# A change to a kernel

A Trainium2 kernel in raw Bass. Each change is traced through the code before it is run; then its result is given, and at the end why.

## The inputs

From the reference program:

~~~python
kernel_name = 'mk_metaformer_d4_conv_nchw256_r4_b543c5'
~~~

The reference program's inputs, by name, type and shape:

~~~text
x: float32 [8, 64, 32, 32]
L0_conv_bn_gamma: float32 [64]
L0_conv_bn_beta: float32 [64]
L0_conv_wk: float32 [64, 64]
L0_conv_bk: float32 [64]
L0_conv_wq: float32 [64, 64]
L0_conv_bq: float32 [64]
L0_conv_wv: float32 [64, 64]
L0_conv_bv: float32 [64]
L0_conv_w_fc1: float32 [2, 2]
L0_conv_b_fc1: float32 [2]
L0_conv_w_fc2: float32 [2, 2]
L0_conv_b_fc2: float32 [2]
L0_conv_w_se: float32 [2]
L0_conv_b_se: float32 []
L0_conv_w_rep: float32 [64, 64]
L0_conv_b_rep: float32 [64]
L0_ffn_gate_w: float32 [64, 16]
L0_ffn_gate_b: float32 [16]
L0_ffn_w1: float32 [16, 64, 128]
L0_ffn_w2: float32 [16, 64, 128]
L0_ffn_w3: float32 [16, 128, 64]
L1_conv_w1: float32 [16, 64]
L1_conv_w2: float32 [64, 16]
L1_conv_w_exp: float32 [8, 16]
L1_conv_weight: float32 [8, 64, 64, 3, 3]
L1_ffn_Wg: float32 [64, 8]
L1_ffn_bg: float32 [8]
L1_ffn_W1: float32 [8, 64, 256]
L1_ffn_b1: float32 [8, 256]
L1_ffn_W2: float32 [8, 256, 64]
L1_ffn_b2: float32 [8, 64]
L2_conv_conv_w: float32 [16, 64]
L2_conv_conv_b: float32 [16]
L2_conv_conv_k_w: float32 []
L2_conv_conv_k_b: float32 []
L2_conv_conv_k2_w: float32 []
L2_conv_conv_k2_b: float32 []
L2_conv_conv_kernel_w: float32 [25]
L2_conv_conv_kernel_b: float32 [25]
L2_conv_conv_kernel2_w: float32 [9]
L2_conv_conv_kernel2_b: float32 [9]
L2_conv_fuse_w: float32 [32, 16]
L2_conv_fuse_b: float32 [32]
L2_conv_adap_b: float32 [16]
L2_conv_atrous_b: float32 [16]
L2_ffn_Wg: float32 [64, 8]
L2_ffn_bg: float32 [8]
L2_ffn_W1: float32 [8, 64, 256]
L2_ffn_b1: float32 [8, 256]
L2_ffn_W2: float32 [8, 256, 64]
L2_ffn_b2: float32 [8, 64]
L3_conv_offset_w: float32 [18, 64, 3, 3]
L3_conv_offset_b: float32 [18]
L3_conv_deform_w: float32 [64, 64, 3, 3]
L3_conv_gn_gamma: float32 [64]
L3_conv_gn_beta: float32 [64]
L3_ffn_gate_w: float32 [64, 16]
L3_ffn_gate_b: float32 [16]
L3_ffn_w1: float32 [16, 64, 128]
L3_ffn_w2: float32 [16, 64, 128]
L3_ffn_w3: float32 [16, 128, 64]
~~~

## The kernel

This version passes the check below. Parts that the changes do not touch are left out, as marked.

~~~python
from contextlib import ExitStack
import numpy as np
import concourse.bass as bass
from concourse import mybir
ALU = mybir.AluOpType
ACT = mybir.ActivationFunctionType
F32 = mybir.dt.float32
F32R = mybir.dt.float32r
AX = mybir.AxisListType
P = 128
B, C, H, W = 8, 64, 32, 32
HALVES = 2
IMAGES = B // HALVES
PIX = H * W
N = IMAGES * PIX
TILES = N // P
BANK = 512
HEADS = 2
HK = C // HEADS
# ... lines 20 to 22 left out
        self.experts, self.hidden = experts, hidden
SWIGLU = Mixture(experts=16, hidden=128)
GELU = Mixture(experts=8, hidden=256)
CHUNK = BANK
CHUNKS = N // CHUNK
# ... lines 28 to 30 left out
def spread(ap, axis, count):
# ... lines 32 to 34 left out
def layer_norm(k, turn, eps, loads, router=None, stats=None):
    nc, x, xn = k.nc, k.x, k.xn
    WIDE = LN_TILES * P
    STEPS = N // WIDE
    ROWS = LN_TILES * HALVES
    t = turn * STEPS
    s, g = k.ln, k.gt
    with ExitStack() as ctx:
        def sb(name, shape):
            return ctx.enter_context(nc.sbuf_tensor(f"ln{turn}_{name}", shape, F32))
        def ps(name, shape):
            return ctx.enter_context(nc.psum_tensor(f"ln{turn}_{name}", shape, F32))
# ... lines 47 to 52 left out
        if router:
            top_two, w, tokens = router
# ... lines 55 to 57 left out
        def _(sp):
# ... lines 59 to 61 left out
            for to, source, semaphore in loads:
                sp.dma_start(to, source).then_inc(semaphore, 16)
# ... lines 64 to 71 left out
        def _(pe):
# ... lines 73 to 89 left out
            def scales(i):
                pe.wait_ge(s.scale, t + i + 1)
                if i >= 2:
                    pe.wait_ge(s.normed, t + i - 1)
                for q in range(LN_TILES):
                    last = pe.matmul(wide[:, i % 2, q * P:(q + 1) * P], k.rows[:, q * P:(q + 1) * P],
                                     scale[:, i % 2, :], start=True, stop=True)
                last.then_inc(s.wide, 1)
            def route(i):
                if i == 0:
                    pe.wait_ge(w.loaded, w.all)
                pe.wait_ge(s.normed, t + i + 1)
                for q in range(i * LN_TILES, (i + 1) * LN_TILES):
                    last = pe.matmul(raw[:, q, :], xn[:, q * P:(q + 1) * P], w.router[:], start=True, stop=True)
                last.then_inc(g.logits, 1)
            if turn == 0:
# ... lines 106 to 112 stand in the diff
                act.wait_ge(s.mean, t + i + 1)
                act.copy(xn[:, cols(i)], mean[:, i % 2, :]).then_inc(s.centred, 1)
                if i >= 2:
                    act.wait_ge(s.var, t + i - 1)
                act.activation(square[:, i % 2, :], mean[:, i % 2, :], ACT.Square).then_inc(s.squared, 1)
            def deviations(i):
                act.wait_ge(s.var, t + i + 1)
                if i >= 2:
                    act.wait_ge(s.scale, t + i - 1)
                act.activation(dev[:, i % 2, :], var[:, i % 2, 0:P], ACT.Sqrt,
                               bias=k.eps[eps][0:ROWS]).then_inc(s.dev, 1)
            def highs(i):
                act.wait_ge(s.normed, t + i + 1)
                act.copy(tokens[0][:, cols(i)], xn[:, cols(i)]).then_inc(g.high, 1)
            staggered(squares, deviations, *([highs] if router else []))
        if router:
            @block.gpsimd
            def _(pool):
                size = w.first.shape[1]
                pieces = [slice(i * size // STEPS, (i + 1) * size // STEPS) for i in range(STEPS)]
                pool.wait_ge(w.loaded, w.all)
                for i in range(STEPS):
                    pool.tensor_copy(w.high[:, pieces[i]], w.first[:, pieces[i]]).then_inc(g.w_high, 1)
# ... lines 136 to 143 left out
        def _(dve):
# ... lines 145 to 160 left out
            elif stats:
                def statistics(i):
                    dve.wait_ge(s.normed, t + i + 1)
                    ins = dve.bn_stats(stats[:, i, :], xn[:, cols(i)])
                    if i == STEPS - 1:
                        ins.then_inc(k.bn.stats, 1)
# ... lines 167 to 170 left out
class TopTwo:
    STEPS = 17
    def __init__(self, k, ctx, m):
        def sb(name, shape):
            return ctx.enter_context(k.nc.sbuf_tensor(f"gt{k.mixtures}_{name}", shape, F32))
        self.k, self.experts = k, m.experts
# ... lines 177 to 182 left out
    def done(self, dve, ins):
        self.step += 1
        ins.then_inc(self.k.gt.step, 1)
        dve.wait_ge(self.k.gt.step, self.step)
    def pick(self, dve, i):
        k, E, T = self.k, self.experts, self.tiles
# ... lines 189 to 194 left out
        self.done(dve, dve.tensor_tensor(hot[:], rank[:], spread(place[:], 2, E), ALU.is_equal))
# ... lines 196 to 203 left out
    def gates(self, dve):
        k, E, T, small = self.k, self.experts, self.tiles, self.small
        dve.wait_ge(k.gt.exp, k.mixtures + 1)
        self.done(dve, dve.tensor_scalar(small[:, 2, :], small[:, 1, :], 1.0, None, ALU.add))
        self.done(dve, dve.reciprocal(small[:, 3, :], small[:, 2, :]))
        self.done(dve, dve.tensor_tensor(small[:, 2, :], small[:, 1, :], small[:, 3, :], ALU.mult))
        self.done(dve, dve.tensor_tensor(self.equal[:], self.one_hot[0][:], spread(small[:, 3, :], 2, E), ALU.mult))
        self.done(dve, dve.tensor_tensor(self.rank[:], self.one_hot[1][:], spread(small[:, 2, :], 2, E), ALU.mult))
        self.done(dve, dve.tensor_tensor(k.gate[:, 0:T * E].rearrange("p (t e) -> p t e", e=E), self.equal[:],
                                         self.rank[:], ALU.add))
        assert self.step == (k.mixtures + 1) * self.STEPS
def half(h):
# ... lines 216 to 221 stand in the diff
        self.k, self.E, self.s = k, E, k.mx
        self.spread = ctx.enter_context(k.nc.sbuf_tensor(name + "gates", [P, self.SLOTS, CHUNK], F32))
# ... lines 224 to 229 stand in the diff
                                self.own[:, i * CHUNK_TILES + q, :], self.k.identity[:])
        last.then_inc(self.s.turned.semaphore, 1)
    def keep(self, act, i, turned):
        self.s.turned.wait(act, i + 1)
        act.copy(self.rows[:, chunk(i)], turned[0:HALVES * self.E, :]).then_inc(self.s.rows.semaphore, 1)
# ... lines 235 to 259 stand in the diff
                self.store(sp, i - 1)
        if last_layer:
            self.store(sp, CHUNKS - 1)
            sp.wait_ge(k.stored, 16 * HALVES * CHUNKS)
    def store(self, sp, i):
        k = self.k
        self.s.added.wait(sp, self.E * (i + 1))
        j, at = i * CHUNK // PIX, i * CHUNK % PIX
        for h in range(HALVES):
            sp.dma_start(k.out[h * IMAGES + j, :, at:at + CHUNK], k.x[half(h), chunk(i)]).then_inc(k.stored, 16)
# ... lines 270 to 283 stand in the diff
    nc, x, s = k.nc, k.x, k.mx
    E = SWIGLU.experts
    SECOND, HIDDEN, OUT, GATED = 2, 2, 2, 3
    STEPS = CHUNKS * E
    name = f"mx{k.mixtures}_"
    weights = (w.high, w.low)
    def sb(n, shape):
        return ctx.enter_context(nc.sbuf_tensor(name + n, shape, F32))
    def ps(n, shape):
        return ctx.enter_context(nc.psum_tensor(name + n, shape, F32))
    hidden, gated = sb("hidden", [P, HIDDEN, HALVES, CHUNK]), sb("gated", [P, GATED, CHUNK])
    first, second = ps("first", [P, HALVES, CHUNK]), ps("second", [P, SECOND, HALVES, CHUNK])
    out = ps("out", [P, OUT, CHUNK])
    gates = Gates(k, ctx, E, name)
    block = ctx.enter_context(nc.Block())
    TURN_AT = 2
    def slot(n):
        i, e = n // E, n % E
        turns = min(CHUNKS - 1, i + (1 if e > TURN_AT else 0))
        return (n + turns + 1) % OUT
    def turn_slot(i):
        return 0 if i == 0 else (slot((i - 1) * E + TURN_AT) + 1) % OUT
    @block.tensor
    def _(pe):
        def first_layer(n):
# ... lines 309 to 321 stand in the diff
            s.hidden.wait(pe, n + 1)
            if n == 0:
                s.rows.wait(pe, 1)
            if n >= 2:
                s.gated.wait(pe, n - 1 if e != TURN_AT + 1 or i + 1 >= CHUNKS else n)
            if e == TURN_AT + 2 and i + 1 < CHUNKS:
                s.rows.wait(pe, i + 2)
            for h in range(HALVES):
                last = pe.matmul(out[half(h), slot(n), :], w.second[:, e * C:(e + 1) * C],
                                 hidden[:, n % HIDDEN, h, :], start=True, stop=True)
            last.then_inc(s.third.semaphore, 1)
        pe.wait_ge(k.gt.step, (k.mixtures + 1) * TopTwo.STEPS)
        gates.turn(pe, 0, out[:, turn_slot(0), :])
        for n in range(STEPS):
            first_layer(n)
            second_layer(n)
            if n >= 1:
                third_layer(n - 1)
                if (n - 1) % E == TURN_AT and (n - 1) // E + 1 < CHUNKS:
                    s.gated.wait(pe, n - 1)
                    gates.turn(pe, (n - 1) // E + 1, out[:, turn_slot((n - 1) // E + 1), :])
        third_layer(STEPS - 1)
    @block.scalar
    def _(act):
        top_two.exponential(act)
        gates.keep(act, 0, out[:, turn_slot(0), :])
        for n in range(STEPS):
            s.first.wait(act, n + 1)
            if n >= HIDDEN:
                s.third.wait(act, n - HIDDEN + 1)
            act.activation(hidden[:, n % HIDDEN], first[:], ACT.Silu).then_inc(s.act.semaphore, 1)
# ... lines 353 to 355 left out
    def _(dve):
        def multiply(n):
            s.act.wait(dve, n + 1)
            s.second.wait(dve, n + 1)
            own = hidden[:, n % HIDDEN]
            dve.tensor_tensor(own, second[:, n % SECOND], own, ALU.mult).then_inc(s.hidden.semaphore, 1)
        def gate(n):
            s.third.wait(dve, n + 1)
            gates.wait(dve, n)
            if n >= GATED:
                s.added.wait(dve, n - GATED + 1)
            dve.tensor_tensor(gated[:, n % GATED, :], out[:, slot(n), :], gates.spread[:, n % gates.SLOTS, :],
                              ALU.mult).then_inc(s.gated.semaphore, 1)
        for i in range(2):
            top_two.pick(dve, i)
        top_two.gates(dve)
        for n in range(STEPS):
            multiply(n)
            if n >= 1:
                gate(n - 1)
# ... lines 376 to 382 stand in the diff
            place = x[:, chunk(n // E)]
            pool.tensor_tensor(place, place, gated[:, n % GATED, :], ALU.add).then_inc(s.added.semaphore, 1)
    @block.sync
    def _(sp):
        gates.serve(sp, last_layer)
    gates.count()
    for signal, count in ((s.first, STEPS), (s.act, STEPS), (s.second, STEPS), (s.hidden, STEPS), (s.third, STEPS)):
        signal.base += count
def mixture_gelu(k, ctx, w, tokens, top_two, last_layer):
# ... lines 392 to 398 stand in the diff
    def sb(n, shape):
        return ctx.enter_context(nc.sbuf_tensor(name + n, shape, F32))
# ... lines 401 to 467 stand in the diff
            e = n % E
            s.third.wait(dve, n + 1)
# ... lines 470 to 476 stand in the diff
            top_two.pick(dve, i)
        top_two.gates(dve)
        for n in range(STEPS):
# ... lines 480 to 486 stand in the diff
            place = x[:, chunk(n // E)]
            pool.tensor_tensor(place, place, gated[:, n % GATED, :], ALU.add).then_inc(s.added.semaphore, 1)
    @block.sync
    def _(sp):
        gates.serve(sp, last_layer)
    gates.count()
    for signal, count in ((s.first, STEPS * F), (s.act, STEPS * F), (s.third, STEPS)):
        signal.base += count
def conv0(k, layer, turn):
    nc, x, xn, s = k.nc, k.x, k.xn, k.c0
    QUADS = HALVES * HEADS
    GROUP = 4
    GROUPS = TILES // GROUP
    with ExitStack() as ctx:
        def sb(name, shape):
            return ctx.enter_context(nc.sbuf_tensor("c0_" + name, shape, F32))
        wk, wqv, cols = sb("wk", [P, P]), sb("wqv", [P, 2 * P]), sb("cols", [P, 5])
        bqv, wrep, fc = sb("bqv", [P, 2 * P]), sb("wrep", [HK, HEADS * C]), sb("fc", [1, 14])
        halves, quads, heads = sb("halves", [P, P]), sb("quads", [P, QUADS]), sb("heads", [P, P])
        gamma, beta, bk, b_rep, b_se = (cols[:, i:i + 1] for i in range(5))
        loads = layer_loads(k, [(wk, "c0_wk"), (wqv, "c0_wqv"), (cols, "c0_cols"), (wrep, "c0_wrep"), (fc, "c0_fc"),
# ... lines 508 to 519 left out
        context, rows = sb("context", [P, IMAGES, HK]), sb("rows", [P, IMAGES])
# ... lines 521 to 524 left out
        ps = ctx.enter_context(nc.psum_tensor("c0_ps", [P, 8, BANK], F32))
# ... lines 526 to 530 left out
        def _(pe):
# ... lines 532 to 544 left out
            for g in range(2 * GROUPS):
# ... lines 546 to 549 left out
                if g >= 2:
                    pe.wait_ge(s.turned, g - 1)
# ... lines 552 to 556 left out
                if g == GROUPS + 1:
                    pe.wait_ge(s.turned, GROUPS)
                    pe.wait_ge(s.key, N // BANK)
# ... lines 560 to 588 left out
            pe.wait_ge(s.turned, 2 * GROUPS)
# ... lines 590 to 601 left out
        def _(act):
# ... lines 603 to 614 left out
            for g in range(2 * GROUPS):
# ... lines 616 to 618 left out
                act.copy(to, ps[:, 6 + g % 2, :]).then_inc(s.turned, 1)
# ... lines 620 to 622 left out
        def _(dve):
            step = [0]
            def done(ins):
                step[0] += 1
                ins.then_inc(s.step, 1)
# ... lines 628 to 633 left out
            for g in range(GROUPS):
                dve.wait_ge(s.qv_ps, g + 1)
                b = 2 + 2 * (g % 2)
                dve.tensor_tensor(qv[:, g * GROUP:(g + 1) * GROUP, :],
                                  ps[:, b:b + 2, :].rearrange("p b (t c) -> p (b t) c", t=2),
                                  spread(bqv[:], 1, GROUP), ALU.add).then_inc(s.qv, 1)
# ... lines 640 to 656 left out
            dve.tensor_reduce(rows[:], context[:], AX.X, ALU.add).then_inc(s.small, 1)
# ... lines 658 to 661 left out
            for i, (wo, bo) in enumerate(((0, 4), (6, 10))):
# ... lines 663 to 668 left out
                ins = dve.tensor_tensor(tiny[:, 4 if i else 6, 0:16].rearrange("p (t m) -> p t m", m=HEADS),
# ... lines 670 to 674 left out
                else:
                    ins.then_inc(s.sigmoid, 1)
# ... lines 677 to 682 left out
            dve.tensor_copy(gate_row[:].rearrange("p (t c) -> p t c", c=HK),
                            spread(tiny[:, 1, 0:16], 2, HK)).then_inc(s.small, 1)
# ... lines 685 to 702 left out
def batch_norm(k, stats, halves, gamma, beta):
    nc, xn, s = k.nc, k.xn, k.bn
    with ExitStack() as ctx:
        own = ctx.enter_context(nc.sbuf_tensor("bn_own", [P, 4], F32))
        both = ctx.enter_context(nc.sbuf_tensor("bn_both", [P, 8], F32))
        ps = ctx.enter_context(nc.psum_tensor("bn_ps", [P, 2], F32))
        block = ctx.enter_context(nc.Block())
        @block.tensor
        def _(pe):
            pe.wait_ge(s.own, 1)
            pe.wait_ge(k.fetched_sem, k.fetched)
            pe.matmul(ps[:], halves[:], own[:, 0:2], start=True, stop=True).then_inc(s.both, 1)
# ... lines 715 to 720 left out
        def _(dve):
            step = [0]
            def done(ins):
                step[0] += 1
                ins.then_inc(s.step, 1)
# ... lines 726 to 729 left out
            dve.scalar_tensor_tensor(out=own[:, 1:2], in0=own[:, 2:3], scalar=own[:, 2:3], in1=own[:, 3:4],
                                     op0=ALU.mult, op1=ALU.add).then_inc(s.own, 1)
# ... lines 732 to 741 left out
def conv1(k, layer, turn):
    nc, x, xn, s = k.nc, k.x, k.xn, k.c1
    EXPERTS, RED, POOL, TAPS = 8, 16, 4, 9
# ... lines 745 to 749 left out
    RING = 4
    with ExitStack() as ctx:
        def sb(name, shape):
            return ctx.enter_context(nc.sbuf_tensor("c1_" + name, shape, F32))
        w1, w2, average = sb("w1", [P, HALVES * RED]), sb("w2", [HALVES * RED, P]), sb("average", [P, P])
        wexp, weight = sb("wexp", [P, EXPERTS * CELLS]), sb("weight", [P, EXPERTS, KERNEL])
        loads = layer_loads(k, [(average, "average"), (w1, "c1_w1"), (w2, "c1_w2"), (weight, "c1_weight")],
# ... lines 757 to 766 left out
        ps = ctx.enter_context(nc.psum_tensor("c1_ps", [P, RING, BANK], F32))
        tiny = ctx.enter_context(nc.psum_tensor("c1_tiny", [P, BANK], F32))
# ... lines 769 to 806 left out
        def _(dve):
            step = [0]
            def done(ins):
                step[0] += 1
                ins.then_inc(s.step, 1)
# ... lines 812 to 845 left out
def conv2(k, layer, turn):
    nc, x, xn, s = k.nc, k.x, k.xn, k.c2
    K, TAPS, A, ATAPS = 5, 25, 3, 9
# ... lines 849 to 851 left out
    with ExitStack() as ctx:
        def sb(name, shape):
            return ctx.enter_context(nc.sbuf_tensor("c2_" + name, shape, F32))
        w, cols = sb("w", [P, Q]), sb("cols", [P, 4])
        row = sb("row", [P, 2 * TAPS + 2 * ATAPS + 4])
        fuse = sb("fuse", [P, 2, P])
        conv_b, adap_b, atrous_b, fuse_b = (cols[:, i:i + 1] for i in range(4))
        loads = layer_loads(k, [(w, "c2_w"), (cols, "c2_cols"), (fuse, "c2_fuse")], [(row, "c2_row")])
# ... lines 860 to 924 left out
        def _(dve):
            step = [0]
            def done(ins):
                step[0] += 1
                ins.then_inc(s.step, 1)
# ... lines 930 to 943 left out
            for t in range(TAPS):
                view = f[:, t // K:t // K + H, t % K:t % K + W]
                if t == 0:
                    ins = dve.tensor_scalar(near[:], view, taps[:, 0:1], adap_b, ALU.mult, ALU.add)
                else:
                    dve.wait_ge(s.near, t)
                    ins = dve.scalar_tensor_tensor(out=near[:], in0=view, scalar=taps[:, t:t + 1], in1=near[:],
                                                   op0=ALU.mult, op1=ALU.add)
                ins.then_inc(s.near, 1)
# ... lines 953 to 958 left out
TAPS = 9
TILE_ROWS = P // W
# ... lines 961 to 963 left out
TAP_GROUP = 3
def conv3(k, layer, turn):
# ... lines 966 to 969 left out
    with ExitStack() as ctx:
        def sb(name, shape, dt=F32):
            return ctx.enter_context(nc.sbuf_tensor("c3_" + name, shape, dt))
        w_off, cols = sb("w_off", [P, TAPS, 4 * TAPS]), sb("cols", [P, 3])
        w_deform = sb("w_deform", [P, TAPS // TAP_GROUP, HALVES * TAP_GROUP * C])
        base, ints, pairs = sb("base", [P, 4 * TAPS]), sb("ints", [P, 2 * H + TILE_ROWS]), sb("pairs", [P, P])
        loads = layer_loads(k, [(w_off, "c3_w_off"), (cols, "c3_cols"), (w_deform, "c3_w_deform"), (base, "c3_base"),
# ... lines 977 to 992 left out
def start_at_one(k, semaphores):
    with ExitStack() as ctx:
        block = ctx.enter_context(k.nc.Block())
        @block.sync
        def _(sp):
            for semaphore in semaphores:
                sp.sem_inc(semaphore, 1)
def offsets(k, PAD, HALF, w_off, off_b, coords, flag):
    nc, xn, s = k.nc, k.xn, k.c3
    ROWS = 4 * TAPS
    LOW_ROW = 64
    PER_BANK = 8
    with ExitStack() as ctx:
        high, low = (ctx.enter_context(nc.sbuf_tensor(f"c3_padded_{n}", [P, IMAGES, PAD, PAD], F32R))
                     for n in ("high", "low"))
        w_parts = ctx.enter_context(nc.sbuf_tensor("c3_w_parts", [P, TAPS, LOW_ROW + ROWS], F32R))
        off = ctx.enter_context(nc.sbuf_tensor("c3_off", [ROWS, N], F32))
        reach = ctx.enter_context(nc.sbuf_tensor("c3_reach", [P, 4], F32))
        most = ctx.enter_context(nc.sbuf_tensor("c3_most", [1, 4], F32))
        ps = ctx.enter_context(nc.psum_tensor("c3_off_ps", [P, 2, BANK], F32))
        turned = ctx.enter_context(nc.psum_tensor("c3_turned", [P, 4, BANK], F32))
# ... lines 1014 to 1036 left out
        def _(pe):
# ... lines 1038 to 1049 left out
            for t in range(TILES):
# ... lines 1051 to 1053 left out
                if t % PER_BANK == PER_BANK - 1:
                    last.then_inc(s.turned, 1)
# ... lines 1056 to 1058 left out
        def _(dve):
            step = [0]
            def done(ins):
                step[0] += 1
                ins.then_inc(s.step, 1)
# ... lines 1064 to 1072 left out
            for c in range(N // BANK):
                dve.wait_ge(s.off_high, c + 1)
                own = off[:, c * BANK:(c + 1) * BANK]
                dve.tensor_tensor(own, own, ps[LOW_ROW:LOW_ROW + ROWS, c % 2, :], ALU.add).then_inc(s.off, 1)
            dve.wait_ge(s.turned, TILES // PER_BANK)
            rows = coords[:].rearrange("p t (n c) -> p t n c", c=2)[:, :, :, 0]
# ... lines 1079 to 1090 left out
def sample_near(k, w_deform, coords, base, ints, y):
# ... lines 1092 to 1094 left out
    ROWS = 2 * TILE_ROWS
    EDGE = REACH + 1
    BANKS, SLOTS, RING = 4, 4, 3
    ITEMS, SUBS, UNITS = TILES * HALVES, TILES * G, IMAGES * XTILES * G
    with ExitStack() as ctx:
        def sb(nm, shape, dt=F32):
            return ctx.enter_context(nc.sbuf_tensor(f"c3_near_{nm}", shape, dt))
        def ps(nm, shape):
            return ctx.enter_context(nc.psum_tensor(f"c3_near_{nm}", shape, F32))
# ... lines 1104 to 1107 left out
        weights = sb("weights", [P, SLOTS, TAP_GROUP, ROWS * W])
        matrix = sb("matrix", [P, HALVES, TAPS, 4, P])
        turned, values_ps = ps("turned", [P, BANKS, BANK]), ps("values_ps", [P, HALVES, BANK])
# ... lines 1111 to 1123 left out
        def _(pe):
# ... lines 1125 to 1135 left out
            def turn(n):
                ty = place_of(n)[1]
                pe.wait_ge(s.weights, HALVES * (n + 1))
                for t in range(TAP_GROUP):
                    c = n * TAP_GROUP + t
                    if c >= BANKS:
                        pe.wait_ge(s.matrix, c - BANKS + 1)
                    for h in range(HALVES):
                        for q in range(2):
                            at = (2 * h + (q if ty % 2 == 0 else 1 - q)) * P
                            last = pe.transpose(turned[:, c % BANKS, at:at + P],
                                                weights[:, (HALVES * n + h) % SLOTS, t, q * P:(q + 1) * P],
                                                k.identity[:])
                    last.then_inc(s.turned, 1)
            def multiply(j, q, g):
# ... lines 1151 to 1156 left out
                for t in range(TAP_GROUP):
# ... lines 1158 to 1160 left out
                    slot = 2 * (q % 2)
# ... lines 1162 to 1193 left out
        def _(act):
            def size(i):
                act.wait_ge(s.dist, i + 1)
                act.activation(dist[:, i % SLOTS], dist[:, i % SLOTS], ACT.Abs).then_inc(s.size, 1)
# ... lines 1198 to 1203 left out
            def keep(n):
                j, ty, g = place_of(n)
                if ty >= 1:
                    act.wait_ge(s.used, product(j, ty - 1, g) + 1)
                elif j >= 1:
                    act.wait_ge(s.used, product(j - 1, QTILES - 1, g) + 1)
                for t in range(TAP_GROUP):
                    c = n * TAP_GROUP + t
                    act.wait_ge(s.turned, c + 1)
                    own = matrix[:, :, g * TAP_GROUP + t, 1:3, :] if ty % 2 == 0 else matrix[:, :, g * TAP_GROUP + t, 0:4:3, :]
                    act.copy(own, turned[:, c % BANKS, :].rearrange("p (h b c) -> p h b c", h=HALVES,
                                                                    c=P)).then_inc(s.matrix, 1)
# ... lines 1216 to 1227 left out
        def _(pool):
            pool.wait_ge(s.position, 1)
            for i in range(ITEMS):
                tile, h = i // HALVES, i % HALVES
                if i >= SLOTS:
                    pool.wait_ge(s.hats, i - SLOTS + 1)
                own = position[:, tile, h * 2 * TAPS:(h + 1) * 2 * TAPS].rearrange("p (t c) -> p t c", c=2)
# ... lines 1235 to 1237 left out
                pool.tensor_tensor(dist[:, i % SLOTS, :, W:W + ROWS], spread(own[:, :, 0], 2, ROWS),
                                   spread(ints[:, start:start + ROWS], 1, TAPS), ALU.subtract).then_inc(s.dist, 1)
        @block.vector
        def _(dve):
            def hat(i):
                dve.wait_ge(s.size, i + 1)
                if i >= SLOTS:
                    dve.wait_ge(s.weights, HALVES * G * (i // HALVES - 1))
                dve.tensor_scalar(hats[:, i % SLOTS], dist[:, i % SLOTS], 1.0, 1.0,
                                  ALU.min, ALU.subtract).then_inc(s.hats, 1)
            def weigh(n, h):
                i, g = n // G * HALVES + h, n % G
                u = HALVES * n + h
                own = hats[:, i % SLOTS, g * TAP_GROUP:(g + 1) * TAP_GROUP, :]
                dve.wait_ge(s.hats, i + 1)
                if n >= 2:
                    dve.wait_ge(s.turned, TAP_GROUP * (n - 1))
                dve.tensor_tensor(weights[:, u % SLOTS].rearrange("p t (r c) -> p t r c", c=W),
                                  spread(own[:, :, W:W + ROWS], 3, W), spread(own[:, :, 0:W], 2, ROWS),
                                  ALU.mult).then_inc(s.weights, 1)
            def keep(j, b):
                dve.wait_ge(s.used, product(j, QTILES // 2 * (b + 1), G - 1) + 1)
                dve.tensor_copy(y[:, j * PIX + b * BANK:j * PIX + (b + 1) * BANK], acc[:, b, :]).then_inc(s.kept, 1)
            dve.tensor_tensor(position[:], coords[:], spread(base[:], 1, TILES), ALU.add).then_inc(s.position, 1)
# ... lines 1262 to 1280 left out
def sample_rest(k, blocks, w_deform, coords, base, ints, y, flag):
    nc, xn, s, name = k.nc, k.xn, k.c3_rest, "rest"
    items = [(ty, h, q0, q1) for ty in range(QTILES) for h in range(HALVES) for q0, q1 in blocks[ty]]
    first = [i == 0 or items[i - 1][:2] != it[:2] for i, it in enumerate(items)]
    last_of = [i + 1 == len(items) or items[i + 1][:2] != it[:2] for i, it in enumerate(items)]
    G = TAPS // TAP_GROUP
    ITEMS, STEPS, SUMS, VALUES = len(items), len(items) * G, HALVES * QTILES, XTILES * G
    VCOLS = TAP_GROUP * C
    RMAX = max(q1 - q0 + 1 for _, _, q0, q1 in items) * TILE_ROWS
    EDGE = REACH + 1
    assert ITEMS % 2 == 0 and STEPS % 2 == 0
    with ExitStack() as ctx:
        def sb(nm, shape, dt=F32):
            return ctx.enter_context(nc.sbuf_tensor(f"c3_{name}_{nm}", shape, dt))
# ... lines 1295 to 1299 left out
        weights = sb("weights", [P, 2, TAP_GROUP, RMAX * W])
        matrix = sb("matrix", [P, 2, TAP_GROUP, RMAX * W])
        turned = ctx.enter_context(nc.psum_tensor(f"c3_{name}_turned", [P, 2, TAP_GROUP, BANK], F32))
# ... lines 1303 to 1312 left out
        def _(pe):
# ... lines 1314 to 1322 left out
            def turn(j, n):
                q0, q1 = items[n // G][2:]
                pe.wait_ge(s.weights, 1 + j * STEPS + n + 1)
                pe.wait_ge(s.matrix, 1 + j * STEPS + max(n - 1, 0))
                for t in range(TAP_GROUP):
                    for q in range(q1 - q0 + 1):
                        last = pe.transpose(turned[:, n % 2, t, q * P:(q + 1) * P],
                                            weights[:, n % 2, t, q * P:(q + 1) * P], k.identity[:])
                last.then_inc(s.turned, 1)
# ... lines 1332 to 1356 left out
        def _(act):
            def body(j):
# ... lines 1359 to 1363 left out
                for n in range(STEPS):
                    q0, q1 = items[n // G][2:]
                    width = (q1 - q0 + 1) * P
                    act.wait_ge(s.turned, 1 + j * STEPS + n + 1)
                    act.wait_ge(s.used, 1 + j * STEPS + max(n - 1, 0))
                    act.copy(matrix[:, n % 2, :, 0:width], turned[:, n % 2, :, 0:width]).then_inc(s.matrix, 1)
            run(act, body)
        @block.gpsimd
        def _(pool):
            def body(j):
                pool.wait_ge(s.position, 1 + j + 1)
                for i, (ty, h, q0, q1) in enumerate(items):
                    pool.wait_ge(s.hats, 1 + j * ITEMS + max(i - 1, 0))
                    own = position[:, ty, h * 2 * TAPS:(h + 1) * 2 * TAPS].rearrange("p (t c) -> p t c", c=2)
                    rows = (q1 - q0 + 1) * TILE_ROWS
# ... lines 1379 to 1386 left out
        def _(dve):
            def body(j):
# ... lines 1389 to 1391 left out
                def negate(i):
                    dve.wait_ge(s.dist, 1 + j * ITEMS + i + 1)
                    dve.wait_ge(s.weights, 1 + j * STEPS + G * max(i - 1, 0))
                    own = dist[:, i % 2, :, 0:used(i)]
# ... lines 1396 to 1401 left out
                def weigh(n):
                    i, g = n // G, n % G
                    rows = used(i) - W
                    own = hats[:, i % 2, g * TAP_GROUP:(g + 1) * TAP_GROUP, :]
                    dve.wait_ge(s.hatted, 1 + j * ITEMS + i + 1)
                    dve.wait_ge(s.turned, 1 + j * STEPS + max(n - 1, 0))
                    dve.tensor_tensor(
                        weights[:, n % 2, :, 0:rows * W].rearrange("p t (r c) -> p t r c", c=W),
                        spread(own[:, :, W:W + rows], 3, W), spread(own[:, :, 0:W], 2, rows),
                        ALU.mult).then_inc(s.weights, 1)
                def keep(i):
                    ty, h = items[i][:2]
                    dve.wait_ge(s.used, 1 + j * STEPS + (i + 1) * G)
                    place = y[half(h), bass.ds(j * PIX + ty * P, P)]
                    source = sum_ps[half(h), (ty * HALVES + h) % 2, 0:P]
                    dve.tensor_tensor(place, place, source, ALU.add).then_inc(s.summed, 1)
# ... lines 1418 to 1421 left out
                dve.tensor_tensor(position[:], coords[:, bass.ds(j * QTILES, QTILES), :],
                                  spread(base[:], 1, QTILES), ALU.add).then_inc(s.position, 1)
# ... lines 1424 to 1439 left out
def group_norm(k, y, pairs, gamma, beta):
    nc, x, s = k.nc, k.x, k.c3
    STATS = PIX // BANK
    with ExitStack() as ctx:
        def sb(name, shape):
            return ctx.enter_context(nc.sbuf_tensor("gn_" + name, shape, F32))
        stats, own = sb("stats", [P, IMAGES * STATS, 6]), sb("own", [P, IMAGES, 4])
# ... lines 1447 to 1450 left out
        def _(pe):
            pe.wait_ge(s.own, 1)
            pe.matmul(mean_ps[:], pairs[:], own[:, :, 0:2], start=True, stop=True).then_inc(s.group, 1)
# ... lines 1454 to 1462 left out
        def _(dve):
            step = [k.c3_steps]
            def done(ins):
                step[0] += 1
                ins.then_inc(s.gn_step, 1)
# ... lines 1468 to 1476 left out
            dve.tensor_tensor(own[:, :, 1], own[:, :, 1], own[:, :, 3], ALU.add).then_inc(s.own, 1)
# ... lines 1478 to 1490 left out
def load_image(k, sp, j):
    for h in range(HALVES):
        sp.dma_start(k.x[h * C:(h + 1) * C, j * PIX:(j + 1) * PIX],
                     k.ins["x"][h * IMAGES + j]).then_inc(k.image_loaded[j], 16)
def load_first(k):
    nc = k.nc
    with ExitStack() as ctx:
        block = ctx.enter_context(nc.Block())
        @block.sync
        def _(sp):
            sp.dma_start(k.centring[:], k.ins["centring"]).then_inc(k.constants, 16)
            load_image(k, sp, 0)
            for to, name in ((k.shifted, "shifted"), (k.rows, "rows")):
                sp.dma_start(to[:], k.ins[name]).then_inc(k.constants, 16)
# ... lines 1505 to 1509 left out
def store_image(k, sp, j):
    for h in range(HALVES):
        sp.dma_start(k.out[h * IMAGES + j], k.x[h * C:(h + 1) * C, j * PIX:(j + 1) * PIX]).then_inc(k.stored, 16)
def layer_loads(k, copies, rows):
    k.fetched += 16 * (len(copies) + len(rows))
    loads = [(to[:], k.ins[name], k.fetched_sem) for to, name in copies]
    loads += [(to[:], k.ins[name].partition_broadcast(P), k.fetched_sem) for to, name in rows]
    return loads + pending_loads(k)
def pending_loads(k):
    loads, k.loads = k.loads, []
    return loads
def mixture_loads(k, layer):
    w, ins = k.w, k.ins
    swiglu = layer in (0, 3)
    m = SWIGLU if swiglu else GELU
    E = m.experts
    w.first = w.first_room[:, 0:2 * P * E]
# ... lines 1527 to 1536 left out
def ffn(k, layer, turn, last_layer):
# ... lines 1538 to 1540 left out
    with ExitStack() as ctx:
        def split(name, columns):
            return [ctx.enter_context(k.nc.sbuf_tensor(f"{name}_{part}{layer}", [P, columns], F32R))
                    for part in ("high", "low")]
        tokens = split("tokens", N)
# ... lines 1546 to 1572 left out
class Counted:
    def __init__(self, semaphore):
        self.semaphore, self.base = semaphore, 0
    def wait(self, engine, count):
        engine.wait_ge(self.semaphore, self.base + count)
class MixtureSignals:
    def __init__(self, new):
        self.turned = Counted(new("mx_turned"))
        self.rows = Counted(new("mx_rows"))
        self.posted = Counted(new("mx_posted"))
        self.gate = [Counted(new(f"mx_gate{i}")) for i in range(Gates.SLOTS)]
        self.first = Counted(new("mx_first"))
        self.act = Counted(new("mx_act"))
        self.second = Counted(new("mx_second"))
        self.hidden = Counted(new("mx_hidden"))
        self.third = Counted(new("mx_third"))
        self.gated = Counted(new("mx_gated"))
# ... lines 1590 to 1593 left out
        self.own = new("bn_own")
# ... lines 1595 to 1611 left out
        self.turned = new("c0_turned")
# ... lines 1613 to 1658 left out
        self.turned = new("c3_turned")
# ... lines 1660 to 1662 left out
        self.own = new("c3_own")
# ... lines 1664 to 1676 left out
        self.weights = new("near_weights")
        self.turned = new("near_turned")
# ... lines 1679 to 1683 left out
class SampleSignals:
    def __init__(self, new, name):
# ... lines 1686 to 1692 left out
        self.weights = new(f"{name}_weights")
        self.turned = new(f"{name}_turned")
        self.matrix = new(f"{name}_matrix")
        self.used = new(f"{name}_used")
        self.summed = new(f"{name}_summed")
        self.all = [self.staged, self.position, self.values_ps, self.values, self.dist, self.hats, self.hatted,
                    self.weights, self.turned, self.matrix, self.used, self.summed]
def build(nc, ins, out, plan):
    with ExitStack() as ctx:
        def sb(name, shape, dt=F32):
            return ctx.enter_context(nc.sbuf_tensor(name, shape, dt))
        def new(name):
            return ctx.enter_context(nc.semaphore(name))
        k = Network()
        k.nc, k.ins, k.out = nc, ins, out
        k.x = sb("x", [P, N])
        k.xn = sb("xn", [P, N])
        k.gate = sb("gate", [P, HALVES * TILES * SWIGLU.experts])
        k.board = nc.dram_tensor("gate_board", (HALVES * SWIGLU.experts, N), F32, kind="Internal").ap()
        k.centring = sb("centring", [P, P])
        k.identity = sb("identity", [P, P])
        k.shifted = sb("shifted", [P, 2 * HALVES * LN_TILES])
        k.rows = sb("rows", [HALVES * LN_TILES, LN_TILES * P])
        k.countdown = sb("countdown", [P, SWIGLU.experts])
        k.eps = {e: sb(f"eps{i}", [P, 1]) for i, e in enumerate((1e-5, 1e-6))}
        k.constants, k.more_constants = new("constants"), new("more_constants")
        k.image_loaded = [new(f"image{j}_loaded") for j in range(IMAGES)]
        k.stored = ctx.enter_context(nc.semaphore("stored"))
        k.ln = LayerNormSignals(new)
        k.gt = GateSignals(new)
        k.mx = MixtureSignals(new)
        k.w = Weights()
        k.w.first_room = sb("w_first", [P, 2 * P * SWIGLU.experts])
        k.w.second = sb("w_second", [P, C * SWIGLU.experts])
        k.w.router_room = sb("w_router", [P, HALVES * SWIGLU.experts])
# ... lines 1728 to 1733 stand in the diff
        k.fetched_sem = ctx.enter_context(nc.semaphore("fetched"))
        k.fetched = 0
        k.bn = BatchNormSignals(new)
        k.c0 = Conv0Signals(new)
        k.c1 = Conv1Signals(new)
        k.c2 = Conv2Signals(new)
        k.c3 = Conv3Signals(new)
        k.c3_steps = 0
        k.c3_near, k.c3_rest = NearSignals(new), SampleSignals(new, "rest")
# ... lines 1743 to 1748 stand in the diff
            if layer != ready:
                k.loads += mixture_loads(k, layer)
                ready = layer
            if what == "ffn":
                ffn(k, layer, turn, last_layer=(place == len(plan) - 1))
                turn += 1
            else:
                turn = what(k, layer, turn)
def lay_out(inputs):
    f = lambda n: np.ascontiguousarray(inputs[n])
    stack = lambda a: np.concatenate([a, a], axis=0)
    def diagonal(a):
        z = np.zeros_like(a)
        return np.concatenate([np.concatenate([a, z], axis=1), np.concatenate([z, a], axis=1)])
    c = {
        "x": f("x").reshape(B, C, PIX),
        "average": diagonal(np.full((C, C), 1.0 / C, np.float32)),
        "centring": diagonal(np.eye(C, dtype=np.float32) - np.float32(1.0 / C)),
        "identity": np.eye(P, dtype=np.float32),
        "rows": np.repeat(np.eye(HALVES * LN_TILES, dtype=np.float32), C, axis=1),
        "shifted": np.concatenate([np.zeros((P, 2 * LN_TILES - 2)), diagonal(np.full((C, 1), 1.0 / C)),
# ... lines 1770 to 1775 stand in the diff
    c["c0_bqv"] = np.concatenate([f(p + "bq"), f(p + "bq"), f(p + "bv"), f(p + "bv")])
    c["c0_cols"] = np.stack([stack(f(p + n)) for n in ("bn_gamma", "bn_beta", "bk", "b_rep")]
                            + [np.broadcast_to(f(p + "b_se"), (P,))], axis=1)
    c["c0_wrep"] = f(p + "w_rep").T.reshape(HEADS, HK, C).transpose(1, 0, 2).reshape(HK, HEADS * C)
    c["c0_fc"] = np.concatenate([f(p + n).reshape(-1) for n in
                                 ("w_fc1", "b_fc1", "w_fc2", "b_fc2", "w_se")]).reshape(1, 14)
    c["halves"] = np.tile(np.eye(C, dtype=np.float32) / HALVES, (HALVES, HALVES))
    c["quads"] = np.repeat(np.eye(HALVES * HEADS, dtype=np.float32), HK, axis=0) / (HK * HK)
    c["heads"] = diagonal(np.tile(np.eye(HK, dtype=np.float32), (HEADS, HEADS)))
    p = "L1_conv_"
    c["c1_w1"] = diagonal(f(p + "w1").T)
    c["c1_w2"] = diagonal(f(p + "w2").T)
    c["c1_wexp"] = f(p + "w_exp").reshape(-1)
    weight = f(p + "weight")
    c["c1_weight"] = stack(weight.transpose(2, 0, 3, 4, 1).reshape(C, weight.shape[0], 9 * C))
    p = "L2_conv_conv_"
    c["c2_w"] = diagonal(f(p + "w").T)
    c["c2_row"] = np.concatenate([f(p + n).reshape(-1) for n in (
        "kernel_w", "kernel_b", "kernel2_w", "kernel2_b", "k_w", "k_b", "k2_w", "k2_b")])
    p = "L2_conv_"
    c["c2_cols"] = np.stack([np.tile(f(p + n), B) for n in ("conv_b", "adap_b", "atrous_b")]
                            + [np.tile(f(p + "fuse_b"), 2 * HALVES)], axis=1)
# ... lines 1798 to 1810 left out
    base = np.stack([(at // W)[:, None] + 0 * tap[None], (at % W)[:, None] - 1 + (tap % 3)[None]], axis=2)
# ... lines 1812 to 1814 left out
    for layer in (0, 3):
        p = f"L{layer}_ffn_"
        E = SWIGLU.experts
        first = np.stack([f(p + "w1"), f(p + "w2")], axis=1)
# ... lines 1819 to 1824 left out
        E = GELU.experts
# ... lines 1826 to 1833 left out
def kernel(**inputs):
# ... lines 1835 to 1838 left out
    ins = {name: nc.dram_tensor(f"in_{name}", a.shape, mybir.dt.from_np(a.dtype), kind="ExternalInput").ap()
# ... lines 1840 to 1844 left out
~~~

## The check

Each version is built for the chip and then run in the instruction-level simulator with its race detector on. The run must end, and the outputs must be finite and agree with the reference within bounds. A version can fail by a data race, a semaphore race, a deadlock, NaN or inf, wrong values, a read of memory that it has not written, or a refusal by the build. The simulator fills memory that was never written with NaN and refuses most reads of bytes that still belong to an earlier tile.

## Change 1, to the kernel above

~~~diff
--- before.py
+++ after.py
@@ -106,7 +106,7 @@
                 pe.wait_ge(k.constants, k.constants_all)
             staggered(means, variances, scales, *([route] if router else []))
             if turn == 0:
-                pe.wait_ge(k.more_constants, 16 * 2)
+                pe.wait_ge(k.more_constants, 16 * 4)
         @block.scalar
         def _(act):
             def squares(i):
@@ -216,6 +216,7 @@
     return slice(h * C, (h + 1) * C)
 def chunk(i):
     return slice(i * CHUNK, (i + 1) * CHUNK)
+AHEAD = 3
 class Gates:
     SLOTS = 4
     def __init__(self, k, ctx, E, name):
@@ -224,6 +225,8 @@
         self.own = k.gate[:, 0:HALVES * TILES * E].rearrange("p (t w) -> p t w", w=HALVES * E)
         self.rows = k.xn[0:HALVES * E, :]
         self.board = k.board[0:HALVES * E, :]
+        self.pieces = k.board.rearrange("r (i c) -> (r i) c", c=CHUNK)
+        self.places = k.places[E]
     def turn(self, pe, i, turned):
         for q in range(CHUNK_TILES):
             last = pe.transpose(turned[0:HALVES * self.E, q * P:(q + 1) * P],
@@ -235,25 +238,22 @@
     def post(self, sp, i):
         self.s.rows.wait(sp, i + 1)
         sp.dma_start(self.board[:, chunk(i)], self.rows[:, chunk(i)]).then_inc(self.s.posted.semaphore, 16)
-    def spread_out(self, sp, n):
+    def spread_out(self, pool, n):
         i, e = n // self.E, n % self.E
         if e == 0:
-            self.s.posted.wait(sp, 16 * (i + 1))
+            self.s.posted.wait(pool, 16 * (i + 1))
         if n >= self.SLOTS:
-            self.s.gated.wait(sp, n - self.SLOTS + 1)
-        for h in range(HALVES):
-            row = h * self.E + e
-            sp.dma_start(self.spread[half(h), n % self.SLOTS, :],
-                         self.board[row, chunk(i)].partition_broadcast(C)).then_inc(
-                             self.s.gate[n % self.SLOTS].semaphore, 16)
+            self.s.gated.wait(pool, n - self.SLOTS + 1)
+        pool.indirect_dma_start(self.spread[:, n % self.SLOTS, :], None, self.pieces,
+                                bass.IndirectOffsetOnAxis(ap=self.places[:, n:n + 1], axis=0)).then_inc(
+                                    self.s.gate[n % self.SLOTS].semaphore, 16)
     def wait(self, dve, n):
-        self.s.gate[n % self.SLOTS].wait(dve, 16 * HALVES * (n // self.SLOTS + 1))
+        self.s.gate[n % self.SLOTS].wait(dve, 16 * (n // self.SLOTS + 1))
     def serve(self, sp, last_layer):
         k, s, E = self.k, self.s, self.E
         self.post(sp, 0)
         for n in range(CHUNKS * E):
             i, e = n // E, n % E
-            self.spread_out(sp, n)
             if e == E // 2 and i + 1 < CHUNKS:
                 self.post(sp, i + 1)
             if last_layer and e == E // 2 and i >= 1:
@@ -270,14 +270,14 @@
     def count(self):
         s, steps = self.s, CHUNKS * self.E
         for gate in s.gate:
-            gate.base += 16 * HALVES * (steps // self.SLOTS)
+            gate.base += 16 * (steps // self.SLOTS)
         for signal, count in ((s.turned, CHUNKS), (s.rows, CHUNKS), (s.posted, 16 * CHUNKS), (s.gated, steps),
                               (s.added, steps)):
             signal.base += count
 def split_product(pe, out, weights, w_own, tokens, t_own):
     for p, (w, t) in enumerate(((0, 0), (0, 1), (1, 0))):
         for h in range(HALVES):
-            last = pe.matmul(out[h], weights[w][half(h), w_own], tokens[t][half(h), t_own],
+            last = pe.matmul(out[:, h, :], weights[w][half(h), w_own], tokens[t][half(h), t_own],
                              start=(p == 0), stop=(p == 2))
     return last
 def mixture_swiglu(k, ctx, w, tokens, top_two, last_layer):
@@ -309,13 +309,13 @@
             e = n % E
             if n >= 1:
                 s.act.wait(pe, n)
-            split_product(pe, [first[:, h, :] for h in range(HALVES)], weights, slice(2 * e * P, (2 * e + 1) * P),
+            split_product(pe, first, weights, slice(2 * e * P, (2 * e + 1) * P),
                           tokens, chunk(n // E)).then_inc(s.first.semaphore, 1)
         def second_layer(n):
             e = n % E
             if n >= SECOND:
                 s.hidden.wait(pe, n - SECOND + 1)
-            split_product(pe, [second[:, n % SECOND, h, :] for h in range(HALVES)], weights, slice((2 * e + 1) * P, (2 * e + 2) * P),
+            split_product(pe, second[:, n % SECOND], weights, slice((2 * e + 1) * P, (2 * e + 2) * P),
                           tokens, chunk(n // E)).then_inc(s.second.semaphore, 1)
         def third_layer(n):
             i, e = n // E, n % E
@@ -376,7 +376,11 @@
         gate(STEPS - 1)
     @block.gpsimd
     def _(pool):
+        for n in range(AHEAD):
+            gates.spread_out(pool, n)
         for n in range(STEPS):
+            if n + AHEAD < STEPS:
+                gates.spread_out(pool, n + AHEAD)
             s.gated.wait(pool, n + 1)
             if n >= 1:
                 s.added.wait(pool, n)
@@ -392,7 +396,7 @@
     nc, x, s = k.nc, k.x, k.mx
     E = GELU.experts
     F = GELU.hidden // P
-    BLOCKS, HIDDEN, OUT, GATED = 3, 4, 2, 3
+    HIDDEN, OUT, GATED = 2, 2, 3
     STEPS = CHUNKS * E
     name = f"mx{k.mixtures}_"
     weights = (w.high, w.low)
@@ -401,67 +405,56 @@
     def ps(n, shape):
         return ctx.enter_context(nc.psum_tensor(name + n, shape, F32))
     hidden, gated = sb("hidden", [P, HIDDEN, F, HALVES, CHUNK]), sb("gated", [P, GATED, CHUNK])
-    first, out = ps("first", [P, BLOCKS, HALVES, CHUNK]), ps("out", [P, OUT, CHUNK])
+    first, out = ps("first", [P, F, HALVES, CHUNK]), ps("out", [P, OUT, CHUNK])
+    turned = ps("turned", [P, CHUNK])
     gates = Gates(k, ctx, E, name)
     block = ctx.enter_context(nc.Block())
-    TURN_AT = 3
-    def slot(n):
-        i, e = n // E, n % E
-        turns = min(CHUNKS - 1, i + (1 if e > TURN_AT else 0))
-        return (n + turns + 1) % OUT
-    def turn_slot(i):
-        return 0 if i == 0 else (slot((i - 1) * E + TURN_AT) + 1) % OUT
     @block.tensor
     def _(pe):
         def first_layer(n):
             e = n % E
             for f in range(F):
-                own = n * F + f
-                if own >= BLOCKS:
-                    s.act.wait(pe, own - BLOCKS + 1)
-                split_product(pe, [first[:, own % BLOCKS, h, :] for h in range(HALVES)], weights, slice((e * F + f) * P, (e * F + f + 1) * P),
+                if n >= 1:
+                    s.act.wait(pe, (n - 1) * F + f + 1)
+                split_product(pe, first[:, f], weights, slice((e * F + f) * P, (e * F + f + 1) * P),
                               tokens, chunk(n // E)).then_inc(s.first.semaphore, 1)
         def second_layer(n):
-            i, e = n // E, n % E
-            if n == 0:
-                s.rows.wait(pe, 1)
-            if n >= 2:
-                s.gated.wait(pe, n - 1 if e != TURN_AT + 1 or i + 1 >= CHUNKS else n)
-            if e == TURN_AT + 2 and i + 1 < CHUNKS:
-                s.rows.wait(pe, i + 2)
+            e = n % E
+            if n >= OUT:
+                s.gated.wait(pe, n - OUT + 1)
             for f in range(F):
                 s.act.wait(pe, n * F + f + 1)
                 for h in range(HALVES):
-                    last = pe.matmul(out[half(h), slot(n), :], w.second[:, (e * F + f) * C:(e * F + f + 1) * C],
+                    last = pe.matmul(out[half(h), n % OUT, :], w.second[:, (e * F + f) * C:(e * F + f + 1) * C],
                                      hidden[:, n % HIDDEN, f, h, :], start=(f == 0), stop=(f == F - 1))
             last.then_inc(s.third.semaphore, 1)
-            if e == TURN_AT and i + 1 < CHUNKS:
-                s.gated.wait(pe, n)
-                gates.turn(pe, i + 1, out[:, turn_slot(i + 1), :])
+        def turn(i):
+            if i >= 1:
+                s.rows.wait(pe, i)
+            gates.turn(pe, i, turned)
         pe.wait_ge(k.gt.step, (k.mixtures + 1) * TopTwo.STEPS)
-        gates.turn(pe, 0, out[:, turn_slot(0), :])
-        for n in range(0, STEPS, 2):
+        turn(0)
+        for n in range(STEPS):
             first_layer(n)
-            first_layer(n + 1)
-            if n >= 2:
-                second_layer(n - 2)
+            if n >= 1:
                 second_layer(n - 1)
-        second_layer(STEPS - 2)
+            if n % E == 1 and n // E + 1 < CHUNKS:
+                turn(n // E + 1)
         second_layer(STEPS - 1)
     @block.scalar
     def _(act):
         top_two.exponential(act)
-        gates.keep(act, 0, out[:, turn_slot(0), :])
+        gates.keep(act, 0, turned)
         for n in range(STEPS):
             e = n % E
             for f in range(F):
                 s.first.wait(act, n * F + f + 1)
                 if n >= HIDDEN and f == 0:
                     s.third.wait(act, n - HIDDEN + 1)
-                act.activation(hidden[:, n % HIDDEN, f], first[:, (n * F + f) % BLOCKS], ACT.Gelu,
+                act.activation(hidden[:, n % HIDDEN, f], first[:, f], ACT.Gelu,
                                bias=w.bias1[:, e * F + f:e * F + f + 1]).then_inc(s.act.semaphore, 1)
-            if n % E == TURN_AT + 2 and n // E + 1 < CHUNKS:
-                gates.keep(act, n // E + 1, out[:, turn_slot(n // E + 1), :])
+            if n % E == 2 and n // E + 1 < CHUNKS:
+                gates.keep(act, n // E + 1, turned)
     @block.vector
     def _(dve):
         def gate(n):
@@ -470,7 +463,7 @@
             gates.wait(dve, n)
             if n >= GATED:
                 s.added.wait(dve, n - GATED + 1)
-            dve.scalar_tensor_tensor(out=gated[:, n % GATED, :], in0=out[:, slot(n), :], scalar=w.bias2[:, e:e + 1],
+            dve.scalar_tensor_tensor(out=gated[:, n % GATED, :], in0=out[:, n % OUT, :], scalar=w.bias2[:, e:e + 1],
                                      in1=gates.spread[:, n % gates.SLOTS, :], op0=ALU.add,
                                      op1=ALU.mult).then_inc(s.gated.semaphore, 1)
         for i in range(2):
@@ -480,7 +473,11 @@
             gate(n)
     @block.gpsimd
     def _(pool):
+        for n in range(AHEAD):
+            gates.spread_out(pool, n)
         for n in range(STEPS):
+            if n + AHEAD < STEPS:
+                gates.spread_out(pool, n + AHEAD)
             s.gated.wait(pool, n + 1)
             if n >= 1:
                 s.added.wait(pool, n)
@@ -1728,6 +1725,8 @@
         k.w.router_bias_room = sb("w_router_bias", [P, SWIGLU.experts])
         k.w.bias1 = sb("w_bias1", [P, 2 * GELU.experts])
         k.w.bias2 = sb("w_bias2", [P, GELU.experts])
+        k.places = {m.experts: sb(f"places{m.experts}", [P, CHUNKS * m.experts], mybir.dt.uint32)
+                    for m in (SWIGLU, GELU)}
         k.w.loaded = ctx.enter_context(nc.semaphore("w_loaded"))
         k.w.all = 0
         k.mixtures = 0
@@ -1743,6 +1742,7 @@
         load_first(k)
         k.loads = [(k.identity[:], ins["identity"], k.more_constants),
                    (k.countdown[:], ins["countdown"], k.more_constants)]
+        k.loads += [(k.places[m.experts][:], ins[f"places{m.experts}"], k.more_constants) for m in (SWIGLU, GELU)]
         turn = 0
         ready = None
         for place, (what, layer) in enumerate(plan):
@@ -1770,6 +1770,10 @@
                                    np.zeros((P, 2 * LN_TILES))], axis=1).astype(np.float32),
         "countdown": np.broadcast_to(np.arange(SWIGLU.experts, 0, -1, dtype=np.float32), (P, SWIGLU.experts)),
     }
+    for m in (SWIGLU, GELU):
+        E = m.experts
+        rows = np.repeat(np.arange(HALVES), C)[:, None] * E + np.tile(np.arange(E), CHUNKS)[None]
+        c[f"places{E}"] = (rows * CHUNKS + np.repeat(np.arange(CHUNKS), E)[None]).astype(np.uint32)
     p = "L0_conv_"
     c["c0_wk"] = diagonal(f(p + "wk").T)
     c["c0_wqv"] = np.concatenate([diagonal(f(p + "wq").T), diagonal(f(p + "wv").T)], axis=1)
~~~

### Trace

1. The diff, hunk by hunk.
- LayerNorm turn 0: the PE wait on `more_constants` goes from 32 to 64.
- `AHEAD = 3`; `Gates` gains `pieces` (a view of the DRAM board) and `places` (indices).
- `spread_out` moves from SP to Pool: one indirect DMA replaces two broadcasts. The gate counts go from 32 to 16 per use. `serve` loses its `spread_out` call.
- `count` and `split_product` are adapted, as are the SwiGLU calls.
- Both Pool blocks issue gathers three items ahead.
- GELU: `first` becomes [P,2,2,512], `hidden` has 2 slots, and a new PSUM `turned` appears. The turn, keep and loop order change.
- `build` and `lay_out`: uint32 `places16` and `places8`, two loads, host tables.

2. Do the indices name the right rows? N = 4096 and CHUNKS = 8. `k.board` is [32, 4096], so `pieces` is [256, 512], and piece r*8+i is row r, chunk i. The table holds `rows * CHUNKS + i` with row = h*E+e. For E=16, n=17 (i=1, e=1), partition 0 gets 9 and partition 64 gets 17*8+1 = 137. The last value is 31*8+7 = 255. For E=8 the largest is 127. Columns number 128 and 64, equal to STEPS. These are the rows the two broadcasts read.

3. Is the gather legal? It is issued from GpSimd, from DRAM to SBUF, with fp32 on both sides. The Trainium skill's DMA page assigns indirect DMAs to GpSimd. Destination partitions are distinct, and a repeated source is allowed. The offset is a [P,1] uint32 column.

4. Who writes `places` before the first gather? `k.loads` carries identity, countdown and two tables, four DMAs of 16 on `more_constants`. The printed wait takes all 64. Any other wait on that semaphore would be in lines left out.

5. Gate slots. Item n waits for 16*(n//4+1): n=0 gives 16, n=4 gives 32, and n=127 gives 512. `count` adds 16*32 = 512 for E=16 and 256 for E=8. The gather into slot 0 for n=4 waits `gated` >= 1, so DVE has read the slot. Only one DMA per slot semaphore is in flight.

6. Can Pool block itself? At n=0 it issues item 3, then waits `gated` 1; items 0 to 2 are already issued. At loop n=1 it issues item 4 after `gated` 1, which it has seen. Near the end, `n + AHEAD < STEPS` stops the gathers. For SwiGLU chunk 1, item 16 is issued at Pool n=13 and needs post 1, hence turn 1, which waits only for `gated` 2. That is reachable.

7. GELU PSUM: `first` takes 4 banks, `out` 2, `turned` 1; 7 of 8. `first[:, f]` is reused after act (n-1)*2+f+1. At n=1, f=0 that is 1; at n=63, f=1 it is 126. `hidden` slot n%2 is rewritten after third n-1, so item n-2 was consumed. `out` slot n%2 waits `gated` n-1, so gate n-2 has finished. All three reuses are closed.

8. `turned` in GELU: `turn(1)` waits `rows` 1, so `keep(0)` has read the bank. `turn(2)` at n=9 waits `rows` 2, raised by `keep(1)` after act item 2. No same-bank overlap is found. PE has no circular wait here: item 2's activations need third 1, issued before `turn(1)`.

9. Space and shapes: `places` adds (128+64)*4 = 768 bytes per partition. GELU `hidden` drops 16 KiB. `split_product` indexes `out[:, h, :]` on [P,2,512] in all callers.

10. The removed call took waits with it. Formerly SP itself executed `posted.wait(sp, 16*(i+1))` before `self.post(sp, i + 1)`. Now SP runs `post(0)` and, at e == E//2, `post(i+1)`, behind only `self.s.rows.wait(sp, i + 2)`. Both posts add 16 to the same `posted` semaphore. Can post 1 be in flight while Pool still waits for post 0?

11. SwiGLU: turn i+1 sits behind `s.gated.wait(pe, n - 1)`, with n = i*16+3, so `gated` >= i*16+2. Gate i*16 required its gather, and that gather was issued after Pool passed `posted` 16*(i+1). So post i+1 is ordered after that wait, through the turn, `rows` and SP.

12. GELU: `turn(1)` is at PE n=1, after `first_layer(1)` and `second_layer(0)`. `second_layer(0)` has no gated wait, since n < OUT. ACT runs items 0, 1, 2; item 2 needs first 5 and 6 and third 1. PE's `first_layer(2)` needs act 3 and 4. None of these needs a gate. Then `keep(1)` raises `rows` to 2, and SP issues `post(1)`. Nothing on this path passed through `posted` or `gated`.

13. Thus post 0 and post 1 may both be outstanding while Pool's first `posted` wait asks for 16. The Trainium skill's DMA page says completion is not FIFO per issuing engine and warns that two in-flight DMAs sharing a semaphore can fill the count between them. Some engines' increments from post 1 can stand in for post 0's.

14. Does a later chunk close it? For chunk i, `keep(i+1)` follows third i*8+1, whose second layer waited `gated` i*8-1. That reaches gate i*8-2, in chunk i-1. For i=1 the gate is item 6; Pool's wait for chunk 1 precedes gather 8. Gate 6 needs only added 4, that is, add 3, while gather 8 is issued at Pool n=5. So the order is missing for i=1, and likewise up to i=6, the last with a following post. The last-layer `store` wait comes after `post(i+1)` in the same trip and reaches only added E*i, so it does not close it either.

15. The practical window is long: several activations over 1024 columns separate keep 0 from keep 1, so post 0 will probably have landed and values may look right. The fault is missing order, which a race detector can report without a bad value. A premature gather would also read an unposted board row, but that follows from the same wait.

16. Weighing: indices, slots, banks and counts close. The GELU `posted` wait can be met by increments of two unordered DMAs from SP. The first fault forecast is a semaphore race on `mx_posted` in a GELU mixture. The doubt is whether the detector treats successive posts from one queue as ordered.

Verdict before the run: it fails with a semaphore race (chance of passing: 37 in 100).

### Result

The version failed with a semaphore race.

~~~text
SemaphoreRace: SP (I-9057) increments semaphore 123:mx_posted from 144 to 160 and is not ordered after Pool (I-8603)'s wait for it >= 144, which can be met by SP (I-9055) (incremented it to 144) and also by this update: on hardware the wait may pass after either.
~~~

## Trying a fix

Steps 12 and 13 found it. SwiGLU leaves the `mx_posted` base at 16 * 8 = 128. SP's I-9055 is GELU's post 0 (to 144), I-9057 is post 1 (to 160), and Pool's I-8603 is the wait for chunk 0.

~~~diff
--- before.py
+++ after.py
@@ -238,4 +238,6 @@
     def post(self, sp, i):
         self.s.rows.wait(sp, i + 1)
+        if i >= 1:
+            self.s.posted.wait(sp, 16 * i)
         sp.dma_start(self.board[:, chunk(i)], self.rows[:, chunk(i)]).then_inc(self.s.posted.semaphore, 16)
     def spread_out(self, pool, n):
~~~

SP now issues post i only after `posted` has all 16 * i, so each increment follows the ones that Pool's wait for the earlier chunk counted. Every later chunk and both mixtures are covered. Post 0 waits for nothing new, so no cycle arises, and no count or space changes. The remaining risk is a hidden fault in the GELU bank order, or gathers over the whole board view being taken to overlap a post. Chance of passing: 83 in 100.

The patched version passed the check.

The pass confirms that making SP wait for the earlier posts' full count closes the race, and that no fault behind it shows in the check. It cures the fault and keeps the gathers on Pool; it gives up only having two posts in flight. That the base of 128 is SwiGLU's, and the race GELU's, rests on the order of layers in left-out lines. A `gated` wait in GELU's `turn`, like SwiGLU's, was another place. The patched version was not run on a chip.

## Why change 1 failed

An increment that a `>=` wait did not count is safe when it is ordered after that wait, or after the increments that the wait counted. The Trainium skill's DMA page gives the hardware reason: the engines finish independently, and two DMAs in flight on one semaphore can fill one another's count. Before the change, SP's own `posted` wait at `e == 0` stood ahead of the next post.

A chip would be exposed too: Pool could gather board bytes that have not landed. Wrong values were not seen in a run.

The trace in hindsight. The forecast was right. Step 10 decided it by listing the wait that left SP; step 12 followed GELU to `post(1)` without a gate, and step 13 gave the rule. Recounted: step 11's `gated` >= i*16+2 exceeds the needed i*16+1, and step 14's `gated` i*8-1 stops at gate i*8-2, short of gate i*8. Step 4 rested in part on lines left out. The result settles step 16's doubt: the detector does not take successive posts on SP's queue as ordered. Step 15's long window is a guess about timing that no run tested. In GELU the patched version orders each post after the earlier increments, not after Pool's wait, and that is enough.

To carry over. When a wait on a DMA semaphore moves from the issuing engine to another, check for each kernel variant that the next DMA on that semaphore is still ordered after the wait for the previous one, or after the previous DMA's full count.
